# Software-pipelining the layer-norm statistics (mean, centering, squaring, variance) of the linear-attention preamble across its batch loop

A Trainium2 kernel in raw Bass, reviewed for correctness before it was run.

## The reference

~~~python
import numpy as np
import jax
import jax.numpy as jnp
def _softmax(x, axis=-1):
    return jax.nn.softmax(x, axis=axis)
def _gelu(x):
    return jax.nn.gelu(x, approximate=True)
def _silu(x):
    return jax.nn.silu(x)
def _sigmoid(x):
    return jax.nn.sigmoid(x)
def _layernorm(x, axis=-1, eps=1e-05):
    m = jnp.mean(x, axis=axis, keepdims=True)
    v = jnp.var(x, axis=axis, keepdims=True)
    return (x - m) / jnp.sqrt(v + eps)
def _scatter_add(tgt, idx, src, axis=0):
    return tgt.at[idx].add(src)
def _segment_sum(src, seg, n):
    return jax.ops.segment_sum(src, seg, n)
kernel_name = 'mk_recurrent_d1_jaxref_r8_69c168'
def setup_inputs(seed: int=0):
    np.random.seed(seed)
    _w = jnp.asarray
    def _L0_attn_setup():
        import jax, jax.numpy as jnp
        import numpy as np
        DIM = 128
        HEADS = 16
        HEAD_DIM = DIM // HEADS
        B, S = (4, 512)
        key = jax.random.key(seed)
        ks = jax.random.split(key, 8)
        sc = 1.0 / np.sqrt(DIM)
        return {'x': jax.random.normal(ks[0], (B, S, DIM), dtype=jnp.float32), 'Wq': jax.random.normal(ks[1], (DIM, DIM), dtype=jnp.float32) * sc, 'Wk': jax.random.normal(ks[2], (DIM, DIM), dtype=jnp.float32) * sc, 'Wv': jax.random.normal(ks[3], (DIM, DIM), dtype=jnp.float32) * sc, 'Wp': jax.random.normal(ks[4], (DIM, DIM), dtype=jnp.float32) * sc, 'bp': jnp.zeros((DIM,), dtype=jnp.float32), 'conv_w': jax.random.normal(ks[5], (DIM, 3), dtype=jnp.float32) * (1.0 / np.sqrt(3.0)), 'conv_b': jnp.zeros((DIM,), dtype=jnp.float32)}
    _L0_attn_in = _L0_attn_setup()
    def _L0_ffn_setup():
        import jax, jax.numpy as jnp
        import numpy as np
        DIM = 128
        DEPTH = 6
        HEADS = 16
        DIM_HEAD = 64
        WINDOW = 32
        INNER = HEADS * DIM_HEAD
        DIM_INNER = int(DIM * 4 * 2 / 3)
        QK_SCALE = 8.0
        def shift_tokens(t):
            a, s = jnp.split(t, 2, -1)
            s = jnp.pad(s, ((0, 0), (1, 0), (0, 0)))[:, :-1]
            return jnp.concatenate([a, s], -1)
        def l2norm(t):
            return t / jnp.maximum(jnp.linalg.norm(t, axis=-1, keepdims=True), 1e-12)
        def rotate_half(x):
            x1, x2 = jnp.split(x, 2, -1)
            return jnp.concatenate([-x2, x1], -1)
        def rotary_tables(n):
            half = jnp.arange(0, DIM_HEAD, 2, dtype=jnp.float32)
            inv_freq = 1.0 / 10000.0 ** (half / DIM_HEAD)
            t = jnp.arange(n, dtype=jnp.float32)
            freqs = t[:, None] * inv_freq[None, :]
            freqs = jnp.concatenate([freqs, freqs], -1)
            base_scale = (half + 0.4 * DIM_HEAD) / (1.4 * DIM_HEAD)
            power = (t - n // 2) / (WINDOW // 2)
            scale = base_scale[None, :] ** power[:, None]
            scale = jnp.concatenate([scale, scale], -1)
            return (freqs, scale)
        def local_attention(q, k, v):
            b, h, n, d = q.shape
            w = WINDOW
            nw = n // w
            bq = q.reshape(b, h, nw, w, d)
            bk = k.reshape(b, h, nw, w, d)
            bv = v.reshape(b, h, nw, w, d)
            def look(t):
                p = jnp.pad(t, ((0, 0), (0, 0), (1, 0), (0, 0), (0, 0)))
                return jnp.concatenate([p[:, :, :nw], p[:, :, 1:]], axis=3)
            bk2, bv2 = (look(bk), look(bv))
            seq = jnp.arange(n).reshape(nw, w)
            seq_p = jnp.pad(seq, ((1, 0), (0, 0)), constant_values=-1)
            jt = jnp.concatenate([seq_p[:nw], seq_p[1:]], axis=1)
            it = seq[:, :, None]
            jb = jt[:, None, :]
            mask = (it < jb) | (it > jb + w) | (jb == -1)
            sim = jnp.einsum('bhwie,bhwje->bhwij', bq, bk2) * QK_SCALE
            sim = jnp.where(mask, -jnp.finfo(sim.dtype).max, sim)
            attn = jax.nn.softmax(sim, -1)
            out = jnp.einsum('bhwij,bhwje->bhwie', attn, bv2)
            return out.reshape(b, h, n, d)
        def attn_layer(x, Wqkv, qs, ksc, Wo):
            b, n, _ = x.shape
            qkv = x @ Wqkv
            q, k, v = jnp.split(qkv, 3, -1)
            sh = lambda t: t.reshape(b, n, HEADS, DIM_HEAD).transpose(0, 2, 1, 3)
            q, k, v = (sh(q), sh(k), sh(v))
            q = l2norm(q) * qs
            k = l2norm(k) * ksc
            freqs, scale = rotary_tables(n)
            cos, sin = (jnp.cos(freqs), jnp.sin(freqs))
            q = q * cos * scale + rotate_half(q) * sin * scale
            inv = 1.0 / scale
            k = k * cos * inv + rotate_half(k) * sin * inv
            out = local_attention(q, k, v)
            out = out.transpose(0, 2, 1, 3).reshape(b, n, INNER)
            return out @ Wo
        def ffn_layer(x, g, bln, W1, b1, W2, b2):
            mu = x.mean(-1, keepdims=True)
            var = ((x - mu) ** 2).mean(-1, keepdims=True)
            xn = (x - mu) / jnp.sqrt(var + 1e-05) * g + bln
            hg = xn @ W1 + b1
            a, gate = jnp.split(hg, 2, -1)
            return a * jax.nn.gelu(gate, approximate=False) @ W2 + b2
        key = jax.random.key(seed)
        ks = jax.random.split(key, 8)
        B, N = (2, 256)
        init = lambda k, shape: jax.random.normal(k, shape, jnp.float32) * 0.02
        return {'x': jax.random.normal(ks[0], (B, N, DIM), jnp.float32), 'Wqkv': init(ks[1], (DEPTH, DIM, 3 * INNER)), 'q_scale': jnp.ones((DEPTH, DIM_HEAD), jnp.float32), 'k_scale': jnp.ones((DEPTH, DIM_HEAD), jnp.float32), 'Wo': init(ks[2], (DEPTH, INNER, DIM)), 'ln_g': jnp.ones((DEPTH, DIM), jnp.float32), 'ln_b': jnp.zeros((DEPTH, DIM), jnp.float32), 'W1': init(ks[3], (DEPTH, DIM, 2 * DIM_INNER)), 'b1': jnp.zeros((DEPTH, 2 * DIM_INNER), jnp.float32), 'W2': init(ks[4], (DEPTH, DIM_INNER, DIM)), 'b2': jnp.zeros((DEPTH, DIM), jnp.float32)}
    _L0_ffn_in = _L0_ffn_setup()
    _d = {'L0_attn_x': _L0_attn_in['x'], 'L0_attn_Wq': _L0_attn_in['Wq'], 'L0_attn_Wk': _L0_attn_in['Wk'], 'L0_attn_Wv': _L0_attn_in['Wv'], 'L0_attn_Wp': _L0_attn_in['Wp'], 'L0_attn_bp': _L0_attn_in['bp'], 'L0_attn_conv_w': _L0_attn_in['conv_w'], 'L0_attn_conv_b': _L0_attn_in['conv_b'], 'L0_ffn_Wqkv': _L0_ffn_in['Wqkv'], 'L0_ffn_q_scale': _L0_ffn_in['q_scale'], 'L0_ffn_k_scale': _L0_ffn_in['k_scale'], 'L0_ffn_Wo': _L0_ffn_in['Wo'], 'L0_ffn_ln_g': _L0_ffn_in['ln_g'], 'L0_ffn_ln_b': _L0_ffn_in['ln_b'], 'L0_ffn_W1': _L0_ffn_in['W1'], 'L0_ffn_b1': _L0_ffn_in['b1'], 'L0_ffn_W2': _L0_ffn_in['W2'], 'L0_ffn_b2': _L0_ffn_in['b2']}
    _x0 = _d['L0_attn_x']
    _d['L0_attn_x'] = jax.random.normal(jax.random.fold_in(jax.random.key(seed), 1), (8, 256, 128), dtype=_x0.dtype)
    del _x0
    return _d
def reference(L0_attn_x, L0_attn_Wq, L0_attn_Wk, L0_attn_Wv, L0_attn_Wp, L0_attn_bp, L0_attn_conv_w, L0_attn_conv_b, L0_ffn_Wqkv, L0_ffn_q_scale, L0_ffn_k_scale, L0_ffn_Wo, L0_ffn_ln_g, L0_ffn_ln_b, L0_ffn_W1, L0_ffn_b1, L0_ffn_W2, L0_ffn_b2):
    def _L0_attn_ref(x, Wq, Wk, Wv, Wp, bp, conv_w, conv_b):
        import jax, jax.numpy as jnp
        import numpy as np
        DIM = 128
        HEADS = 16
        HEAD_DIM = DIM // HEADS
        B, S = (4, 512)
        b, s, d = x.shape
        def split_heads(t):
            return t.reshape(b, s, HEADS, HEAD_DIM).transpose(0, 2, 1, 3)
        q = split_heads(x @ Wq.T)
        k = split_heads(x @ Wk.T)
        v = split_heads(x @ Wv.T)
        q = jax.nn.elu(q) + 1.0
        k = jax.nn.elu(k) + 1.0
        kv_state = jnp.einsum('bhnd,bhne->bhde', k, v)
        k_state = k.sum(axis=2)
        attn_out = jnp.einsum('bhnd,bhde->bhne', q, kv_state)
        denom = jnp.maximum(jnp.einsum('bhnd,bhd->bhn', q, k_state), 1e-06)[..., None]
        attn_out = (attn_out / denom).transpose(0, 2, 1, 3).reshape(b, s, d)
        xp = jnp.pad(x, ((0, 0), (1, 1), (0, 0)))
        local = xp[:, :-2, :] * conv_w[:, 0] + xp[:, 1:-1, :] * conv_w[:, 1] + xp[:, 2:, :] * conv_w[:, 2] + conv_b
        return (attn_out + local) @ Wp.T + bp
    def _L0_ffn_ref(x, Wqkv, q_scale, k_scale, Wo, ln_g, ln_b, W1, b1, W2, b2):
        import jax, jax.numpy as jnp
        import numpy as np
        DIM = 128
        DEPTH = 6
        HEADS = 16
        DIM_HEAD = 64
        WINDOW = 32
        INNER = HEADS * DIM_HEAD
        DIM_INNER = int(DIM * 4 * 2 / 3)
        QK_SCALE = 8.0
        def shift_tokens(t):
            a, s = jnp.split(t, 2, -1)
            s = jnp.pad(s, ((0, 0), (1, 0), (0, 0)))[:, :-1]
            return jnp.concatenate([a, s], -1)
        def l2norm(t):
            return t / jnp.maximum(jnp.linalg.norm(t, axis=-1, keepdims=True), 1e-12)
        def rotate_half(x):
            x1, x2 = jnp.split(x, 2, -1)
            return jnp.concatenate([-x2, x1], -1)
        def rotary_tables(n):
            half = jnp.arange(0, DIM_HEAD, 2, dtype=jnp.float32)
            inv_freq = 1.0 / 10000.0 ** (half / DIM_HEAD)
            t = jnp.arange(n, dtype=jnp.float32)
            freqs = t[:, None] * inv_freq[None, :]
            freqs = jnp.concatenate([freqs, freqs], -1)
            base_scale = (half + 0.4 * DIM_HEAD) / (1.4 * DIM_HEAD)
            power = (t - n // 2) / (WINDOW // 2)
            scale = base_scale[None, :] ** power[:, None]
            scale = jnp.concatenate([scale, scale], -1)
            return (freqs, scale)
        def local_attention(q, k, v):
            b, h, n, d = q.shape
            w = WINDOW
            nw = n // w
            bq = q.reshape(b, h, nw, w, d)
            bk = k.reshape(b, h, nw, w, d)
            bv = v.reshape(b, h, nw, w, d)
            def look(t):
                p = jnp.pad(t, ((0, 0), (0, 0), (1, 0), (0, 0), (0, 0)))
                return jnp.concatenate([p[:, :, :nw], p[:, :, 1:]], axis=3)
            bk2, bv2 = (look(bk), look(bv))
            seq = jnp.arange(n).reshape(nw, w)
            seq_p = jnp.pad(seq, ((1, 0), (0, 0)), constant_values=-1)
            jt = jnp.concatenate([seq_p[:nw], seq_p[1:]], axis=1)
            it = seq[:, :, None]
            jb = jt[:, None, :]
            mask = (it < jb) | (it > jb + w) | (jb == -1)
            sim = jnp.einsum('bhwie,bhwje->bhwij', bq, bk2) * QK_SCALE
            sim = jnp.where(mask, -jnp.finfo(sim.dtype).max, sim)
            attn = jax.nn.softmax(sim, -1)
            out = jnp.einsum('bhwij,bhwje->bhwie', attn, bv2)
            return out.reshape(b, h, n, d)
        def attn_layer(x, Wqkv, qs, ksc, Wo):
            b, n, _ = x.shape
            qkv = x @ Wqkv
            q, k, v = jnp.split(qkv, 3, -1)
            sh = lambda t: t.reshape(b, n, HEADS, DIM_HEAD).transpose(0, 2, 1, 3)
            q, k, v = (sh(q), sh(k), sh(v))
            q = l2norm(q) * qs
            k = l2norm(k) * ksc
            freqs, scale = rotary_tables(n)
            cos, sin = (jnp.cos(freqs), jnp.sin(freqs))
            q = q * cos * scale + rotate_half(q) * sin * scale
            inv = 1.0 / scale
            k = k * cos * inv + rotate_half(k) * sin * inv
            out = local_attention(q, k, v)
            out = out.transpose(0, 2, 1, 3).reshape(b, n, INNER)
            return out @ Wo
        def ffn_layer(x, g, bln, W1, b1, W2, b2):
            mu = x.mean(-1, keepdims=True)
            var = ((x - mu) ** 2).mean(-1, keepdims=True)
            xn = (x - mu) / jnp.sqrt(var + 1e-05) * g + bln
            hg = xn @ W1 + b1
            a, gate = jnp.split(hg, 2, -1)
            return a * jax.nn.gelu(gate, approximate=False) @ W2 + b2
        for i in range(DEPTH):
            x = attn_layer(shift_tokens(x), Wqkv[i], q_scale[i], k_scale[i], Wo[i]) + x
            x = ffn_layer(shift_tokens(x), ln_g[i], ln_b[i], W1[i], b1[i], W2[i], b2[i]) + x
        return x
    x = L0_attn_x
    xn = _layernorm(x, axis=-1)
    s = _L0_attn_ref(xn, L0_attn_Wq, L0_attn_Wk, L0_attn_Wv, L0_attn_Wp, L0_attn_bp, L0_attn_conv_w, L0_attn_conv_b)
    g = _silu(_L0_ffn_ref(xn, L0_ffn_Wqkv, L0_ffn_q_scale, L0_ffn_k_scale, L0_ffn_Wo, L0_ffn_ln_g, L0_ffn_ln_b, L0_ffn_W1, L0_ffn_b1, L0_ffn_W2, L0_ffn_b2))
    x = x + s * g
    return x
_drawn_inputs = setup_inputs
def setup_inputs(seed=0):
    import zlib
    import numpy as np
    out = dict(_drawn_inputs(seed))
    spreads = {'L0_attn_bp': (0.0, 0.1),
     'L0_attn_conv_b': (0.0, 0.1),
     'L0_ffn_q_scale': (1.0, 0.6),
     'L0_ffn_k_scale': (1.0, 0.6),
     'L0_ffn_ln_g': (1.0, 0.6),
     'L0_ffn_ln_b': (0.0, 0.8),
     'L0_ffn_b1': (0.0, 0.8),
     'L0_ffn_b2': (0.0, 0.1)}
    factors = {'L0_attn_Wq': 6.454, 'L0_attn_Wk': 3.438, 'L0_ffn_W1': 3.175, 'L0_ffn_W2': 3.13}
    for name, (base, spread) in spreads.items():
        noise = np.random.default_rng([zlib.crc32(name.encode()), seed]).standard_normal(out[name].shape)
        drawn = base * np.exp(spread * noise) if base else spread * noise
        out[name] = jnp.asarray(drawn.astype(out[name].dtype))
    for name, factor in factors.items():
        out[name] = (out[name] * factor).astype(out[name].dtype)
    return out
~~~

## The kernel before

This version passed the check below.

Parts that the change does not touch are left out, as marked.

~~~python
from contextlib import ExitStack
import numpy as np
import concourse.bass as bass
from concourse import mybir
F32 = mybir.dt.float32
F32R = mybir.dt.float32r
BF16 = mybir.dt.bfloat16
ALU = mybir.AluOpType
ACT = mybir.ActivationFunctionType
AX = mybir.AxisListType.X
P = 128
BATCHES, TOKENS, DIM = 8, 256, 128
DEPTH, HEADS, HEAD, WINDOW = 6, 16, 64, 32
INNER = HEADS * HEAD
FF = DIM * 4 * 2 // 3
QK_SCALE = 8.0
ALL = BATCHES * TOKENS
TILES = TOKENS // P
OCTET = 8 * HEAD
PAIRS = OCTET // P
CHUNKS = INNER // P
UNITS = 4
STEPS = DEPTH * BATCHES
LAG = 3
SLICES = 8
SLICE = 3 * INNER // SLICES
FF_ROWS = [min(P, FF - P * i) for i in range((FF + P - 1) // P)]
FF_N = len(FF_ROWS)
MASKED = -1.0e30
SQ_SCALE = 2.0 ** 16
LN_EPS = 1e-5
LINEAR_HEAD = DIM // HEADS
PRE_DVE = ["center", "var", "newton_a", "newton_b", "rstd", "xn", "keep", "q_neg", "k_neg", "v_copy",
           "conv_mid", "conv_left", "conv_right", "q_feat", "k_feat", "kv_state", "k_state", "den",
           "den_inv", "attn", "mix"]
PRE_ACT = ["square", "ln", "rsqrt", "q_exp", "k_exp", "out"]
PRE_PE = ["mean", "var", "qkv", "state", "read", "out"]
def build(nc, x, wq, wk, wv, wp, bp, conv_w, conv_b, wqkv, q_scale, k_scale, wo, ln_g, ln_b, w1, b1, w2, b2,
          rotary, masks, eye, head_block, out):
    with ExitStack() as ctx:
        def sb(name, shape, dt=F32):
            return ctx.enter_context(nc.sbuf_tensor(name, shape, dt))
        def bank(name):
            return ctx.enter_context(nc.psum_tensor(name, [P, 512], F32))
        def sem(name):
            return ctx.enter_context(nc.semaphore(name))
        x_in = sb("x_in", [P, ALL])
        x_run = sb("x_run", [P, ALL])
        s_out = sb("s_out", [P, ALL])
        w_hi = sb("w_hi", [P, 2 * 3 * INNER], F32R)
        w_lo = sb("w_lo", [P, 2 * 3 * INNER], F32R)
        w_raw = sb("w_raw", [P, 2 * SLICE])
        wo_sb = sb("wo_sb", [P, CHUNKS, DIM])
        w1_sb = sb("w1_sb", [P, 2 * FF])
        w2_sb = sb("w2_sb", [P, FF_N, DIM])
        b1_sb = sb("b1_sb", [P, 2 * FF_N])
        b2_sb = sb("b2_sb", [P, 1])
        ln_sb = sb("ln_sb", [P, 2])
        table = sb("table", [P, DEPTH * 4 * TILES * HEAD])
        ident = sb("ident", [P, P])
        ident_b = sb("ident_b", [P, P], BF16)
        mask_b = sb("mask_b", [P, TILES, 512], BF16)
        mean_w = sb("mean_w", [P, P])
        xs_hi = sb("xs_hi", [P, TOKENS], F32R)
        xs_lo = sb("xs_lo", [P, TOKENS], F32R)
# ... lines 66 to 83 left out
        v_back = sb("v_back", [P, UNITS, OCTET])
        attn_t = sb("attn_t", [P, CHUNKS, TOKENS])
        x_mid = sb("x_mid", [P, 2 * TOKENS])
        xs = sb("xs", [P, TOKENS])
        xc = sb("xc", [P, TOKENS])
        lnt = sb("lnt", [P, 6, TOKENS])
        xn = sb("xn", [P, TOKENS])
        ff_a = sb("ff_a", [P, FF_N, TOKENS])
        ff_g = sb("ff_g", [P, FF_N, TOKENS])
        pre = qk_rot[:].rearrange("p a b c -> p (a b c)")
        wqt, wkvt, wpt = attn_t[:, 0, 0:P], attn_t[:, 1, :], attn_t[:, 2, 0:P]
        bp_sb, conv_sb, convb_sb = attn_t[:, 3, 0:1], attn_t[:, 3, 1:4], attn_t[:, 3, 4:5]
        block_sb = attn_t[:, 4, 0:P]
        ones = attn_t[:, 5, 0:P]
        qsc = attn_t[:, 6:8, :].rearrange("p a b -> p (a b)")
        ksc = prob[:, 0, 0:DEPTH * HEAD]
        rot_sb = squares[:, 0, 0:4 * TILES * HEAD]
        mask_f = qk[:, 0].rearrange("p a b -> p (a b)")
        ps_q, ps_k, ps_v, ps_qs, ps_tk, ps_po, ps_a, ps_f = (
            bank(n) for n in ("ps_q", "ps_k", "ps_v", "ps_qs", "ps_tk", "ps_po", "ps_a", "ps_f"))
        x_loaded, consts_loaded, raw_loaded, out_stored = sem("x_loaded"), sem("consts_loaded"), sem("raw_loaded"), sem("out_stored")
        wo_loaded, w1_loaded, w2_loaded, ln_loaded = (sem("wo_loaded_0"), sem("wo_loaded_1")), sem("w1_loaded"), sem("w2_loaded"), sem("ln_loaded")
        v_shifted = [sem(f"v_shifted_{j}") for j in range(UNITS)]
        memset_done, zeros_ready = sem("memset_done"), sem("zeros_ready")
        consts_ready, table_ready, w_split, w_rounded = sem("consts_ready"), sem("table_ready"), sem("w_split"), sem("w_rounded")
        pre_pe, pre_act, pre_dve = sem("pre_pe"), sem("pre_act"), sem("pre_dve")
        pool_passed = sem("pool_passed")
        x_ready, xs_rounded, xs_ready = sem("x_ready"), sem("xs_rounded"), sem("xs_ready")
        q_done, k_done, v_done = sem("q_done"), sem("k_done"), sem("v_done")
        tq_done, tk_done, pt_done, s_done, o_done = sem("tq_done"), sem("tk_done"), sem("pt_done"), sem("s_done"), sem("o_done")
        wo_half_done, wo_done, mean_done, var_done, ff1_done, ff2_done = sem("wo_half_done"), sem("wo_done"), sem("mean_done"), sem("var_done"), sem("ff1_done"), sem("ff2_done")
        q_squared, k_squared, v_copied, q_turned, k_turned, p_turned, exp_done, attn_copied = (
            sem(n) for n in ("q_squared", "k_squared", "v_copied", "q_turned", "k_turned", "p_turned", "exp_done", "attn_copied"))
        ssq_logged, rn_started, ln_squared, ln_logged, ln_started, ff1_copied, gelu_done, silu_exp = (
            sem(n) for n in ("ssq_logged", "rn_started", "ln_squared", "ln_logged", "ln_started", "ff1_copied", "gelu_done", "silu_exp"))
        q_scaled, k_scaled, ssq_done, ssq_clamped, rn_step, rnorm_done = (
            sem(n) for n in ("q_scaled", "k_scaled", "ssq_done", "ssq_clamped", "rn_step", "rnorm_done"))
        max_done, sub_done, sum_done, inv_done = sem("max_done"), sem("sub_done"), sem("sum_done"), sem("inv_done")
        xs_shifted, mid_done, centered, var_ready, ln_step, xn_ready, ff_mixed, final, final_step = (
            sem(n) for n in ("xs_shifted", "mid_done", "centered", "var_ready", "ln_step", "xn_ready", "ff_mixed", "final", "final_step"))
        q_added, k_added, q_normed, k_normed, p_normed = (
            sem(n) for n in ("q_added", "k_added", "q_normed", "k_normed", "p_normed"))
        CONSTS = 16 * 16
        def live(u):
            return not isinstance(u, int) or 0 <= u < UNITS * STEPS
        def live_batch(m):
            return not isinstance(m, int) or 0 <= m < STEPS
        def wait(eng, s, value):
            if not isinstance(value, int) or value > 0:
                eng.wait_ge(s, value)
        def columns(m):
            if isinstance(m, int):
                return slice(m % BATCHES * TOKENS, m % BATCHES * TOKENS + TOKENS)
# ... lines 137 to 139 left out
        def iterations(eng, body, last_layer_differs=False):
            for n in range(LAG):
                body(n)
            if last_layer_differs:
                with eng.Fori(LAG, (DEPTH - 1) * BATCHES) as n:
                    body(n)
                with eng.Fori((DEPTH - 1) * BATCHES, STEPS - 1) as n:
                    body(n, True)
                body(STEPS - 1)
            else:
# ... lines 150 to 163 left out
        def _(sp):
            for b in range(BATCHES):
                sp.dma_start(x_in[:, columns(b)], x[:, columns(b)]).then_inc(x_loaded, 16)
            for dst, src in ((rot_sb, rotary), (qsc[:, 0:DEPTH * HEAD], q_scale.partition_broadcast(P)),
                             (ksc, k_scale.partition_broadcast(P)), (wqt, wq), (wkvt[:, 0:P], wk),
                             (wkvt[:, P:2 * P], wv), (wpt, wp), (bp_sb, bp), (conv_sb, conv_w), (convb_sb, conv_b),
                             (block_sb, head_block), (ident[:], eye), (mask_f, masks)):
                sp.dma_start(dst, src).then_inc(consts_loaded, 16)
# ... lines 172 to 212 left out
            for k in range(2, SLICES):
                load_slice(k)
            def body(n, b=3, l=0, slices=True):
                if slices:
                    load_slice(n + SLICES)
# ... lines 218 to 243 left out
            for b in range(BATCHES):
                wait(sp, final, b + 1)
                sp.dma_start(out[:, columns(b)], s_out[:, columns(b)]).then_inc(out_stored, 16)
            sp.wait_ge(out_stored, 16 * BATCHES)
        @block.gpsimd
        def _(pool):
# ... lines 250 to 271 left out
            def split_slice(k):
# ... lines 273 to 278 left out
                passed()
                nc.gpsimd.tensor_tensor(w_lo[:, to], raw, w_hi[:, to].bitcast(F32), ALU.subtract).then_inc(w_split, 1)
            for k in range(SLICES):
                split_slice(k)
# ... lines 283 to 302 left out
                pool.wait_ge(gelu_done, m + 1)
                nc.gpsimd.tensor_tensor(ff_a[:], ff_a[:], ff_g[:], ALU.mult).then_inc(ff_mixed, 1)
            def body(n, last_layer=False):
                split = n < (DEPTH - 1) * BATCHES if isinstance(n, int) else not last_layer
                for j in range(UNITS):
                    u = UNITS * n + j
                    if live(u - 2):
                        divide(u - 2, j % 2)
                    if live(u):
                        add_halves(u, j % 2)
                    if j == 1 and live_batch(n - 3):
                        ff_gate(n - 3)
                    if j == 2 and split:
                        wait(pool, v_done, UNITS * n)
                        split_slice(n + SLICES)
                    if live(u):
                        normalise(u, j % 2)
            iterations(pool, body, last_layer_differs=True)
        @block.tensor
        def _(pe):
            def mm(o, lhs, rhs, start, stop, **kw):
                return nc.tensor.matmul(o, lhs, rhs, start=start, stop=stop, **kw)
            pe.wait_ge(x_loaded, 16 * BATCHES)
            pe.wait_ge(consts_ready, 1)
            pe.wait_ge(memset_done, 1)
            with pe.Fori(0, BATCHES) as b:
                def dve(step):
                    pe.wait_ge(pre_dve, b * len(PRE_DVE) + PRE_DVE.index(step) + 1)
                def act(step, ago=0):
                    pe.wait_ge(pre_act, b * len(PRE_ACT) + PRE_ACT.index(step) + 1)
                xn_b = pre[:, 0:TOKENS]
                mm(ps_q[:, 0:TOKENS], mean_w[:], x_in[:, columns(b)], True, True).then_inc(pre_pe, 1)
                act("square")
                mm(ps_k[:, 0:TOKENS], mean_w[:], pre[:, 512:768], True, True).then_inc(pre_pe, 1)
                dve("xn")
                mm(ps_qs[:, 0:TOKENS], wqt, xn_b, True, True)
                for t in range(TILES):
                    last = mm(ps_tk[:, 256 * t:256 * t + 256], pre[:, P * t:P * t + P], wkvt, True, True)
                last.then_inc(pre_pe, 1)
                dve("k_feat")
                kf = pre[:, 1024:1280]
                vf = pre[:, 1280:1536]
                for t in range(TILES):
                    mm(ps_v[:, 0:P], kf[:, P * t:P * t + P], vf[:, P * t:P * t + P], t == 0, t == TILES - 1)
                for t in range(TILES):
                    last = mm(ps_v[:, P:2 * P], kf[:, P * t:P * t + P], ones, t == 0, t == TILES - 1)
                last.then_inc(pre_pe, 1)
                dve("k_state")
                qf = pre[:, 768:1024]
                mm(ps_a[:, 0:TOKENS], lnt[:, 0, 0:P], qf, True, True)
                mm(ps_a[:, TOKENS:2 * TOKENS], lnt[:, 1, 0:P], qf, True, True).then_inc(pre_pe, 1)
                dve("mix")
                mm(ps_f[:, 0:TOKENS], wpt, lnt[:, 5, :], True, True).then_inc(pre_pe, 1)
                act("out")
            def turn_qk(u, i, s):
                ps, normed, read, done = ((ps_qs, q_normed, sub_done, tq_done), (ps_tk, k_normed, k_turned, tk_done))[i]
                wait(pe, read, u)
                pe.wait_ge(normed, u + 1)
                for c in range(PAIRS):
                    last = nc.tensor.transpose(ps[:, P * c:P * c + P], qk[:, s, i, P * c:P * c + P], ident[:])
                last.then_inc(done, 1)
            def turn_p(u, s):
                wait(pe, attn_copied, u)
                pe.wait_ge(p_normed, u + 1)
                for c in range(PAIRS):
                    last = nc.tensor.transpose(ps_po[:, P * c:P * c + P], prob[:, s, P * c:P * c + P], ident[:])
                last.then_inc(pt_done, 1)
            def project(n, j, i, ps, free, done):
                u = UNITS * n + j
                octet, tile = j // 2, j % 2
                if j == 0 and i == 0:
                    pe.wait_ge(xs_ready, n + 1)
                    pe.wait_ge(w_split, n // BATCHES * SLICES + SLICES)
                wait(pe, free, u)
                toks = slice(P * tile, P * tile + P)
                cols = span(n // BATCHES % 2 * (3 * INNER) + i * INNER + octet * OCTET, OCTET)
                mm(ps[:], xs_hi[:, toks], w_hi[:, cols], True, False)
                mm(ps[:], xs_hi[:, toks], w_lo[:, cols], False, False)
                mm(ps[:], xs_lo[:, toks], w_hi[:, cols], False, True).then_inc(done, 1)
            def scores(u, j, s):
                octet, tile = j // 2, j % 2
                pe.wait_ge(q_turned, u + 1)
                pe.wait_ge(k_turned, u + 1)
                mm(ps_qs[:], ident_b[:], mask_b[:, tile, :], True, True)
                for odd in range(2):
                    for c in range(PAIRS):
                        for half in range(2):
                            w = 2 * half + odd
                            g = 2 * c + half
                            last = mm(ps_qs[64 * odd:64 * odd + 64, 64 * g:64 * g + 64],
                                      q_bd[:, s, 4 * c + w].rearrange("p a b -> p (a b)"),
                                      k_t[:, octet, c, WINDOW * (4 * tile + w):WINDOW * (4 * tile + w) + 64],
                                      False, True, skip_group_check=True)
                last.then_inc(s_done, 1)
            def values(u, n, j, s):
                pe.wait_ge(p_turned, u + 1)
                pe.wait_ge(v_shifted[j], (n + 1) * (32 if j % 2 else 16))
                for head in range(2):
                    for c in range(PAIRS):
                        for odd in range(2):
                            v = v_own if odd else v_back
                            o = ps_po[64 * head:64 * head + 64, P * c:P * c + P].rearrange(
                                "p (h o q) -> p h o q", h=2, o=2)[:, :, odd, :]
                            last = mm(o, v[:, j, 64 * (2 * c + head):64 * (2 * c + head) + 64],
                                      p_bd[:, s, 4 * c + 2 * odd + head].rearrange("p a b -> p (a b)"), True, True,
                                      skip_group_check=True)
                last.then_inc(o_done, 1)
            def out_projection(m, h):
# ... lines 411 to 414 left out
                for c in range(CHUNKS // 2):
                    c += h * CHUNKS // 2
                    last = mm(ps_a[:, 0:TOKENS], wo_sb[:, c, :], attn_t[:, c, :], c == 0, c == CHUNKS - 1)
                last.then_inc((wo_half_done, wo_done)[h], 1)
            def ln_mean(m):
                pe.wait_ge(xs_shifted, 2 * m + 2)
                mm(ps_a[:, TOKENS:2 * TOKENS], mean_w[:], xs[:], True, True).then_inc(mean_done, 1)
            def ln_variance(m):
                pe.wait_ge(ln_squared, m + 1)
                wait(pe, ff1_copied, FF_N * m)
                mm(ps_f[:, 0:TOKENS], mean_w[:], lnt[:, 0, :], True, True).then_inc(var_done, 1)
            def ff_up(m, i):
                rows = FF_ROWS[i]
# ... lines 428 to 431 left out
                else:
                    pe.wait_ge(ff1_copied, FF_N * m + i)
                mm(ps_f[0:rows, 0:TOKENS], w1_sb[:, P * i:P * i + rows], xn[:], True, True)
                mm(ps_f[0:rows, TOKENS:2 * TOKENS], w1_sb[:, FF + P * i:FF + P * i + rows], xn[:], True, True
                   ).then_inc(ff1_done, 1)
            def ff_down(m):
# ... lines 438 to 441 left out
                for i, rows in enumerate(FF_ROWS):
                    last = mm(ps_f[:, 0:TOKENS], w2_sb[0:rows, i, :], ff_a[0:rows, i, :], i == 0, i == FF_N - 1)
                last.then_inc(ff2_done, 1)
            def body(n):
                for j in range(UNITS):
                    u = UNITS * n + j
                    for i, ps, free, done in ((0, ps_q, q_squared, q_done), (1, ps_k, k_squared, k_done)):
                        if live(u):
                            project(n, j, i, ps, free, done)
# ... lines 451 to 455 left out
                            ff_down(n - 3)
                        if i == 0 and j == 3 and live_batch(n - 2):
                            ff_up(n - 2, 1)
                        if live(u - 1):
                            turn_qk(u - 1, i, (j - 1) % 2)
                    if live(u):
                        project(n, j, 2, ps_v, v_copied, v_done)
                    if live(u - 2):
                        turn_p(u - 2, j % 2)
                    if j == 1 and live_batch(n - 1):
                        out_projection(n - 1, 0)
                    if live(u - 1):
                        scores(u - 1, (j - 1) % UNITS, (j - 1) % 2)
                    if j == 0 and live_batch(n - 3):
                        ff_up(n - 3, 2)
                    if j == 2 and live_batch(n - 2):
                        ff_up(n - 2, 0)
                    if j == 3 and live_batch(n - 1):
                        out_projection(n - 1, 1)
                    if live(u - 2):
                        values(u - 2, n if j >= 2 else n - 1, (j - 2) % UNITS, j % 2)
            iterations(pe, body)
        @block.scalar
        def _(act):
            nc.scalar.preload_act_table_set("natural_log_exp_and_others")
            with act.Fori(0, BATCHES) as b:
                def dve(step):
                    act.wait_ge(pre_dve, b * len(PRE_DVE) + PRE_DVE.index(step) + 1)
                def own(step):
                    act.wait_ge(pre_act, b * len(PRE_ACT) + PRE_ACT.index(step) + 1)
                dve("center")
                nc.scalar.activation(pre[:, 512:768], pre[:, 256:512], ACT.Square).then_inc(pre_act, 1)
                dve("var")
                nc.scalar.activation(lnt[:, 2, :], lnt[:, 3, :], ACT.Ln).then_inc(pre_act, 1)
                own("ln")
                nc.scalar.activation(lnt[:, 4, :], lnt[:, 2, :], ACT.Exp, scale=-0.5).then_inc(pre_act, 1)
                dve("q_neg")
                nc.scalar.activation(pre[:, 1536:1792], pre[:, 1536:1792], ACT.Exp).then_inc(pre_act, 1)
                dve("k_neg")
                nc.scalar.activation(pre[:, 1792:2048], pre[:, 1792:2048], ACT.Exp).then_inc(pre_act, 1)
                act.wait_ge(pre_pe, (b + 1) * len(PRE_PE))
                nc.scalar.activation(s_out[:, columns(b)], ps_f[:, 0:TOKENS], ACT.Identity,
                                     bias=bp_sb).then_inc(pre_act, 1)
            def copy(o, i):
                return nc.scalar.copy(o, i)
            def squares_of(u, i, s):
                wait(act, ssq_done, 2 * (u - 2) + i + 1)
                act.wait_ge((q_scaled, k_scaled)[i], u + 1)
                nc.scalar.activation(squares[:, s, OCTET * i:OCTET * i + OCTET], (ps_q, ps_k)[i][:], ACT.Square
                                     ).then_inc((q_squared, k_squared)[i], 1)
            def keep_v(u, j):
                wait(act, o_done, u - 2)
                act.wait_ge(v_done, u + 1)
                copy(v_own[:, j, :], ps_v[:]).then_inc(v_copied, 1)
            def keep_turned(u, j, s):
                octet, tile = j // 2, j % 2
                wait(act, s_done, u - 1)
                act.wait_ge(tq_done, u + 1)
                for h in range(2):
                    rows = slice(64 * h, 64 * h + 64)
                    last = copy(q_bd[rows, s, :, h, :], ps_qs[rows, :].rearrange("p (g q) -> p g q", q=WINDOW))
                last.then_inc(q_turned, 1)
                act.wait_ge(tk_done, u + 1)
                copy(k_t[:, octet, :, WINDOW + P * tile:WINDOW + P * tile + P],
                     ps_tk[:].rearrange("p (c t) -> p c t", t=P)).then_inc(k_turned, 1)
            def keep_p(u, s):
                wait(act, o_done, u - 1)
                act.wait_ge(pt_done, u + 1)
# ... lines 524 to 538 left out
            def ln_square(m):
                act.wait_ge(centered, m + 1)
                nc.scalar.activation(lnt[:, 0, :], xc[:], ACT.Square).then_inc(ln_squared, 1)
            def ln_start(m):
                act.wait_ge(var_ready, m + 1)
# ... lines 544 to 546 left out
            def ff_copy(m, i):
                rows = FF_ROWS[i]
                act.wait_ge(ff1_done, FF_N * m + i + 1)
                if i == 0:
                    wait(act, ff2_done, m)
                    act.wait_ge(w1_loaded, m // BATCHES * 32 + 32)
                nc.scalar.activation(ff_a[0:rows, i, :], ps_f[0:rows, 0:TOKENS], ACT.Identity,
                                     bias=b1_sb[0:rows, i:i + 1])
                nc.scalar.activation(ff_g[0:rows, i, :], ps_f[0:rows, TOKENS:2 * TOKENS], ACT.Identity,
                                     bias=b1_sb[0:rows, FF_N + i:FF_N + i + 1]).then_inc(ff1_copied, 1)
            def gelu(m):
                act.wait_ge(ff1_copied, FF_N * (m + 1))
                nc.scalar.activation(ff_g[:].rearrange("p a b -> p (a b)"),
                                     ff_g[:].rearrange("p a b -> p (a b)"), ACT.Gelu).then_inc(gelu_done, 1)
            def silu_start(b):
                act.wait_ge(x_ready, STEPS + b + 1)
                nc.scalar.activation(silu_e[:, columns(b)], x_run[:, columns(b)],
                                     ACT.Exp, scale=-1.0).then_inc(silu_exp, 1)
            def body(n):
# ... lines 566 to 589 left out
                    if live(u - 1):
                        act.wait_ge(sub_done, u)
                        nc.scalar.activation(prob[:, (j - 1) % 2, :], prob[:, (j - 1) % 2, :], ACT.Exp,
                                             scale=QK_SCALE).then_inc(exp_done, 1)
                    if live(u):
                        keep_v(u, j)
                    if live(u - 2):
                        keep_attention(u - 2, n if j >= 2 else n - 1, (j - 2) % UNITS)
                    if j == 0 and live_batch(n - 3):
                        gelu(n - 3)
                    for b in silu_at(n, j):
                        silu_start(b)
            iterations(act, body)
        @block.vector
        def _(dve):
            V = nc.vector
            V.memset(mean_w[:], 1.0 / P)
            V.memset(ones, 1.0)
            V.memset(xs_hi[64:P, 0:1].bitcast(F32), 0.0)
            V.memset(xs_lo[64:P, 0:1].bitcast(F32), 0.0)
            V.memset(xs[64:P, 0:1], 0.0).then_inc(memset_done, 1)
            dve.wait_ge(consts_loaded, 16 * 13)
            V.tensor_copy(ident_b[:], ident[:])
            V.tensor_copy(mask_b[:].rearrange("p a b -> p (a b)"), mask_f).then_inc(consts_ready, 1)
            dve.wait_ge(x_loaded, 16 * BATCHES)
            with dve.Fori(0, BATCHES) as b:
                def step(name, ins):
                    ins.then_inc(pre_dve, 1)
                def own(name):
                    dve.wait_ge(pre_dve, b * len(PRE_DVE) + PRE_DVE.index(name) + 1)
                def pe(name):
                    dve.wait_ge(pre_pe, b * len(PRE_PE) + PRE_PE.index(name) + 1)
                def act(name):
                    dve.wait_ge(pre_act, b * len(PRE_ACT) + PRE_ACT.index(name) + 1)
                xn_b, xc_b = pre[:, 0:256], pre[:, 256:512]
                q_f, k_f, v_f = pre[:, 768:1024], pre[:, 1024:1280], pre[:, 1280:1536]
                q_e, k_e = pre[:, 1536:1792], pre[:, 1792:2048]
                kv = ps_tk[:].rearrange("p (t c) -> p t c", t=TILES)
                def tiled(t):
                    return t.rearrange("p (t c) -> p t c", t=TILES)
                var, r0 = lnt[:, 3, :], lnt[:, 4, :]
                pe("mean")
                step("center", V.tensor_tensor(xc_b, x_in[:, columns(b)], ps_q[:, 0:TOKENS], ALU.subtract))
                pe("var")
                step("var", V.tensor_scalar(var, ps_k[:, 0:TOKENS], LN_EPS, None, ALU.add))
                act("rsqrt")
                own("var")
                step("newton_a", V.scalar_tensor_tensor(out=lnt[:, 2, :], in0=var, scalar=-0.5, in1=r0,
                                                        op0=ALU.mult, op1=ALU.mult))
                own("newton_a")
                step("newton_b", V.tensor_tensor(lnt[:, 5, :], lnt[:, 2, :], r0, ALU.mult))
                own("newton_b")
                step("rstd", V.scalar_tensor_tensor(out=lnt[:, 2, :], in0=lnt[:, 5, :], scalar=1.5, in1=r0,
                                                    op0=ALU.add, op1=ALU.mult))
                own("rstd")
                step("xn", V.tensor_tensor(xn_b, xc_b, lnt[:, 2, :], ALU.mult))
                own("xn")
                step("keep", V.tensor_copy(x_run[:, columns(b)], xn_b))
                pe("qkv")
                step("q_neg", V.tensor_scalar(q_e, ps_qs[:, 0:TOKENS], 0.0, None, ALU.min))
                step("k_neg", V.tensor_scalar(tiled(k_e), kv[:, :, 0:P], 0.0, None, ALU.min))
                step("v_copy", V.tensor_copy(tiled(v_f), kv[:, :, P:2 * P]))
                mix = lnt[:, 2, :]
                step("conv_mid", V.tensor_scalar(mix, xn_b, conv_sb[:, 1:2], convb_sb, ALU.mult, ALU.add))
                own("conv_mid")
                step("conv_left", V.scalar_tensor_tensor(out=mix[:, 1:TOKENS], in0=xn_b[:, 0:TOKENS - 1],
                                                         scalar=conv_sb[:, 0:1], in1=mix[:, 1:TOKENS],
                                                         op0=ALU.mult, op1=ALU.add))
                own("conv_left")
                step("conv_right", V.scalar_tensor_tensor(out=mix[:, 0:TOKENS - 1], in0=xn_b[:, 1:TOKENS],
                                                          scalar=conv_sb[:, 2:3], in1=mix[:, 0:TOKENS - 1],
                                                          op0=ALU.mult, op1=ALU.add))
                act("q_exp")
                step("q_feat", V.scalar_tensor_tensor(out=q_f, in0=ps_qs[:, 0:TOKENS], scalar=0.0, in1=q_e,
                                                      op0=ALU.max, op1=ALU.add))
                act("k_exp")
                step("k_feat", V.scalar_tensor_tensor(out=tiled(k_f), in0=kv[:, :, 0:P], scalar=0.0, in1=tiled(k_e),
                                                      op0=ALU.max, op1=ALU.add))
                pe("state")
                step("kv_state", V.tensor_tensor(lnt[:, 0, 0:P], ps_v[:, 0:P], block_sb, ALU.mult))
                step("k_state", V.tensor_tensor(lnt[:, 1, 0:P], ps_v[:, P:2 * P], block_sb, ALU.mult))
                pe("read")
                step("den", V.tensor_scalar(lnt[:, 3, :], ps_a[:, TOKENS:2 * TOKENS], 1e-6, None, ALU.max))
                own("den")
                step("den_inv", V.reciprocal(lnt[:, 4, :], lnt[:, 3, :]))
                own("den_inv")
                step("attn", V.tensor_tensor(lnt[:, 3, :], ps_a[:, 0:TOKENS], lnt[:, 4, :], ALU.mult))
                own("attn")
                own("conv_right")
                step("mix", V.tensor_tensor(lnt[:, 5, :], lnt[:, 3, :], mix, ALU.add))
                dve.wait_ge(pre_act, (b + 1) * len(PRE_ACT))
            V.sem_inc(x_ready, BATCHES)
            def heads(t):
                return t.rearrange("p (h d) -> p h d", d=HEAD)
            def halves(t):
                return t.rearrange("p (h a c) -> p h a c", a=2, c=HEAD // 2)
            def round_x(n):
                dve.wait_ge(x_ready, n + 1)
                wait(dve, v_done, UNITS * n)
                b = n % BATCHES * TOKENS
                low, high = slice(0, TOKENS), slice(1, TOKENS)
                V.tensor_copy(xs_hi[0:64, low], x_run[0:64, span(b, TOKENS)])
                V.tensor_copy(xs_hi[64:P, high], x_run[64:P, span(b, TOKENS - 1)]).then_inc(xs_rounded, 1)
                dve.wait_ge(xs_rounded, n + 1)
                V.tensor_tensor(xs_lo[0:64, low], x_run[0:64, span(b, TOKENS)], xs_hi[0:64, low].bitcast(F32), ALU.subtract)
                V.tensor_tensor(xs_lo[64:P, high], x_run[64:P, span(b, TOKENS - 1)],
                                xs_hi[64:P, high].bitcast(F32), ALU.subtract).then_inc(xs_ready, 1)
            def rotate(n, j):
                u = UNITS * n + j
                s = j % 2
                tile = j % 2
                wait(dve, tk_done, u - 1)
                for i, ps, done, scaled, added in ((0, ps_q, q_done, q_scaled, q_added),
                                                   (1, ps_k, k_done, k_scaled, k_added)):
                    wait(dve, added, u - 1)
                    dve.wait_ge(done, u + 1)
# ... lines 706 to 735 left out
            def less_max(u, s):
                dve.wait_ge(max_done, u + 1)
                wait(dve, pt_done, u - 1)
                V.tensor_tensor(heads(prob[:, s, :]), heads(ps_qs[:]),
                                row_max[:, s, :].unsqueeze(2).to_broadcast([P, 8, HEAD]),
                                ALU.subtract).then_inc(sub_done, 1)
            def sums(u, s):
                dve.wait_ge(exp_done, u + 1)
# ... lines 744 to 754 left out
            def keep_mid(m):
                V.tensor_tensor(x_mid[:, span(m % 2 * TOKENS, TOKENS)], x_run[:, columns(m)],
                                ps_a[:, 0:TOKENS], ALU.add).then_inc(mid_done, 1)
            def ln_center(m):
                dve.wait_ge(mean_done, m + 1)
                dve.wait_ge(xs_shifted, 2 * m + 2)
                V.tensor_tensor(xc[:], xs[:], ps_a[:, TOKENS:2 * TOKENS], ALU.subtract).then_inc(centered, 1)
            def ln_var(m):
                dve.wait_ge(var_done, m + 1)
                V.tensor_scalar(lnt[:, 1, :], ps_f[:, 0:TOKENS], LN_EPS, -0.5, ALU.add, ALU.mult).then_inc(var_ready, 1)
            def ln_refine(m):
                dve.wait_ge(ln_started, m + 1)
# ... lines 767 to 775 left out
            def ln_scale(m):
                dve.wait_ge(ln_step, 4 * m + 4)
                wait(dve, ff1_done, FF_N * m)
                dve.wait_ge(ln_loaded, m // BATCHES * 32 + 32)
                V.tensor_scalar(xn[:], lnt[:, 4, :], ln_sb[:, 0:1], ln_sb[:, 1:2], ALU.mult, ALU.add).then_inc(xn_ready, 1)
            def after_ff(m):
                dve.wait_ge(ff2_done, m + 1)
                dve.wait_ge(w2_loaded, m // BATCHES * 32 + 32)
                V.scalar_tensor_tensor(out=x_run[:, columns(m)], in0=ps_f[:, 0:TOKENS], scalar=b2_sb[:, 0:1],
                                       in1=x_mid[:, span(m % 2 * TOKENS, TOKENS)], op0=ALU.add, op1=ALU.add).then_inc(x_ready, 1)
            def silu(b):
                c = columns(b)
                e = silu_e[:, c]
                dve.wait_ge(silu_exp, b + 1)
# ... lines 790 to 794 left out
                dve.wait_ge(final_step, 4 * b + 3)
                V.tensor_tensor(e, e, s_out[:, c], ALU.mult).then_inc(final_step, 1)
                dve.wait_ge(final_step, 4 * b + 4)
                V.tensor_tensor(s_out[:, c], e, x_in[:, c], ALU.add).then_inc(final, 1)
            def body(n):
                for j in range(UNITS):
# ... lines 801 to 870 left out
def kernel(**inputs):
# ... lines 872 to 896 left out
    aps = [nc.dram_tensor("in_" + k, v.shape, mybir.dt.from_np(v.dtype), kind="ExternalInput").ap()
           for k, v in arrays.items()]
    out = nc.dram_tensor("out", (P, ALL), F32, kind="ExternalOutput").ap()
# ... lines 900 to 904 left out
~~~

## The change

The preamble loop over eight batches computed each batch's mean, centered input, square and variance at the top of its own trip, so three engines waited on one another in a chain. The change starts these four steps for batch `b + 1` inside trip `b`, in the shadow of the attention read, with a prologue for batch 0 and four semaphores of their own. The output activation stays at the end of ScalarE's trip, now after the square for batch `b + 1`, and the full joins on it at the end of each trip are dropped. The last trip computes statistics for a wrapped batch 0 that nobody uses.

~~~diff
--- before.py
+++ after.py
@@ -29,13 +29,13 @@
 MASKED = -1.0e30
 SQ_SCALE = 2.0 ** 16
 LN_EPS = 1e-5
 LINEAR_HEAD = DIM // HEADS
-PRE_DVE = ["center", "var", "newton_a", "newton_b", "rstd", "xn", "keep", "q_neg", "k_neg", "v_copy",
+PRE_DVE = ["var", "newton_a", "newton_b", "rstd", "xn", "keep", "q_neg", "k_neg", "v_copy",
            "conv_mid", "conv_left", "conv_right", "q_feat", "k_feat", "kv_state", "k_state", "den",
            "den_inv", "attn", "mix"]
-PRE_ACT = ["square", "ln", "rsqrt", "q_exp", "k_exp", "out"]
-PRE_PE = ["mean", "var", "qkv", "state", "read", "out"]
+PRE_ACT = ["ln", "rsqrt", "q_exp", "k_exp"]
+PRE_PE = ["qkv", "state", "read", "out"]
 def build(nc, x, wq, wk, wv, wp, bp, conv_w, conv_b, wqkv, q_scale, k_scale, wo, ln_g, ln_b, w1, b1, w2, b2,
           rotary, masks, eye, head_block, out):
     with ExitStack() as ctx:
         def sb(name, shape, dt=F32):
@@ -105,8 +105,10 @@
         wo_loaded, w1_loaded, w2_loaded, ln_loaded = (sem("wo_loaded_0"), sem("wo_loaded_1")), sem("w1_loaded"), sem("w2_loaded"), sem("ln_loaded")
         v_shifted = [sem(f"v_shifted_{j}") for j in range(UNITS)]
         memset_done, zeros_ready = sem("memset_done"), sem("zeros_ready")
         consts_ready, table_ready, w_split, w_rounded = sem("consts_ready"), sem("table_ready"), sem("w_split"), sem("w_rounded")
+        pre_mean, pre_centered, pre_squared, pre_var = (
+            sem(n) for n in ("pre_mean", "pre_centered", "pre_squared", "pre_var"))
         pre_pe, pre_act, pre_dve = sem("pre_pe"), sem("pre_act"), sem("pre_dve")
         pool_passed = sem("pool_passed")
         x_ready, xs_rounded, xs_ready = sem("x_ready"), sem("xs_rounded"), sem("xs_ready")
         q_done, k_done, v_done = sem("q_done"), sem("k_done"), sem("v_done")
@@ -324,17 +326,19 @@
                 return nc.tensor.matmul(o, lhs, rhs, start=start, stop=stop, **kw)
             pe.wait_ge(x_loaded, 16 * BATCHES)
             pe.wait_ge(consts_ready, 1)
             pe.wait_ge(memset_done, 1)
+            def pre_mean_of(b):
+                mm(ps_q[:, 0:TOKENS], mean_w[:], x_in[:, columns(b)], True, True).then_inc(pre_mean, 1)
+            def pre_var_of(b):
+                pe.wait_ge(pre_squared, b + 1)
+                mm(ps_k[:, 0:TOKENS], mean_w[:], pre[:, 512:768], True, True).then_inc(pre_var, 1)
+            pre_mean_of(0)
+            pre_var_of(0)
             with pe.Fori(0, BATCHES) as b:
                 def dve(step):
                     pe.wait_ge(pre_dve, b * len(PRE_DVE) + PRE_DVE.index(step) + 1)
-                def act(step, ago=0):
-                    pe.wait_ge(pre_act, b * len(PRE_ACT) + PRE_ACT.index(step) + 1)
                 xn_b = pre[:, 0:TOKENS]
-                mm(ps_q[:, 0:TOKENS], mean_w[:], x_in[:, columns(b)], True, True).then_inc(pre_pe, 1)
-                act("square")
-                mm(ps_k[:, 0:TOKENS], mean_w[:], pre[:, 512:768], True, True).then_inc(pre_pe, 1)
                 dve("xn")
                 mm(ps_qs[:, 0:TOKENS], wqt, xn_b, True, True)
                 for t in range(TILES):
                     last = mm(ps_tk[:, 256 * t:256 * t + 256], pre[:, P * t:P * t + P], wkvt, True, True)
@@ -346,15 +350,16 @@
                     mm(ps_v[:, 0:P], kf[:, P * t:P * t + P], vf[:, P * t:P * t + P], t == 0, t == TILES - 1)
                 for t in range(TILES):
                     last = mm(ps_v[:, P:2 * P], kf[:, P * t:P * t + P], ones, t == 0, t == TILES - 1)
                 last.then_inc(pre_pe, 1)
+                pre_mean_of(b + 1)
                 dve("k_state")
                 qf = pre[:, 768:1024]
                 mm(ps_a[:, 0:TOKENS], lnt[:, 0, 0:P], qf, True, True)
                 mm(ps_a[:, TOKENS:2 * TOKENS], lnt[:, 1, 0:P], qf, True, True).then_inc(pre_pe, 1)
+                pre_var_of(b + 1)
                 dve("mix")
                 mm(ps_f[:, 0:TOKENS], wpt, lnt[:, 5, :], True, True).then_inc(pre_pe, 1)
-                act("out")
             def turn_qk(u, i, s):
                 ps, normed, read, done = ((ps_qs, q_normed, sub_done, tq_done), (ps_tk, k_normed, k_turned, tk_done))[i]
                 wait(pe, read, u)
                 pe.wait_ge(normed, u + 1)
@@ -477,26 +482,30 @@
             iterations(pe, body)
         @block.scalar
         def _(act):
             nc.scalar.preload_act_table_set("natural_log_exp_and_others")
+            def linear_out(b):
+                act.wait_ge(pre_pe, (b + 1) * len(PRE_PE))
+                nc.scalar.activation(s_out[:, columns(b)], ps_f[:, 0:TOKENS], ACT.Identity, bias=bp_sb)
+            def pre_square(b):
+                act.wait_ge(pre_centered, b + 1)
+                nc.scalar.activation(pre[:, 512:768], pre[:, 256:512], ACT.Square).then_inc(pre_squared, 1)
+            pre_square(0)
             with act.Fori(0, BATCHES) as b:
                 def dve(step):
                     act.wait_ge(pre_dve, b * len(PRE_DVE) + PRE_DVE.index(step) + 1)
                 def own(step):
                     act.wait_ge(pre_act, b * len(PRE_ACT) + PRE_ACT.index(step) + 1)
-                dve("center")
-                nc.scalar.activation(pre[:, 512:768], pre[:, 256:512], ACT.Square).then_inc(pre_act, 1)
                 dve("var")
                 nc.scalar.activation(lnt[:, 2, :], lnt[:, 3, :], ACT.Ln).then_inc(pre_act, 1)
                 own("ln")
                 nc.scalar.activation(lnt[:, 4, :], lnt[:, 2, :], ACT.Exp, scale=-0.5).then_inc(pre_act, 1)
                 dve("q_neg")
                 nc.scalar.activation(pre[:, 1536:1792], pre[:, 1536:1792], ACT.Exp).then_inc(pre_act, 1)
                 dve("k_neg")
                 nc.scalar.activation(pre[:, 1792:2048], pre[:, 1792:2048], ACT.Exp).then_inc(pre_act, 1)
-                act.wait_ge(pre_pe, (b + 1) * len(PRE_PE))
-                nc.scalar.activation(s_out[:, columns(b)], ps_f[:, 0:TOKENS], ACT.Identity,
-                                     bias=bp_sb).then_inc(pre_act, 1)
+                pre_square(b + 1)
+                linear_out(b)
             def copy(o, i):
                 return nc.scalar.copy(o, i)
             def squares_of(u, i, s):
                 wait(act, ssq_done, 2 * (u - 2) + i + 1)
@@ -611,8 +620,12 @@
             dve.wait_ge(consts_loaded, 16 * 13)
             V.tensor_copy(ident_b[:], ident[:])
             V.tensor_copy(mask_b[:].rearrange("p a b -> p (a b)"), mask_f).then_inc(consts_ready, 1)
             dve.wait_ge(x_loaded, 16 * BATCHES)
+            def pre_center(b):
+                dve.wait_ge(pre_mean, b + 1)
+                V.tensor_tensor(pre[:, 256:512], x_in[:, columns(b)], ps_q[:, 0:TOKENS], ALU.subtract).then_inc(pre_centered, 1)
+            pre_center(0)
             with dve.Fori(0, BATCHES) as b:
                 def step(name, ins):
                     ins.then_inc(pre_dve, 1)
                 def own(name):
@@ -627,11 +640,9 @@
                 kv = ps_tk[:].rearrange("p (t c) -> p t c", t=TILES)
                 def tiled(t):
                     return t.rearrange("p (t c) -> p t c", t=TILES)
                 var, r0 = lnt[:, 3, :], lnt[:, 4, :]
-                pe("mean")
-                step("center", V.tensor_tensor(xc_b, x_in[:, columns(b)], ps_q[:, 0:TOKENS], ALU.subtract))
-                pe("var")
+                dve.wait_ge(pre_var, b + 1)
                 step("var", V.tensor_scalar(var, ps_k[:, 0:TOKENS], LN_EPS, None, ALU.add))
                 act("rsqrt")
                 own("var")
                 step("newton_a", V.scalar_tensor_tensor(out=lnt[:, 2, :], in0=var, scalar=-0.5, in1=r0,
@@ -667,8 +678,9 @@
                                                       op0=ALU.max, op1=ALU.add))
                 pe("state")
                 step("kv_state", V.tensor_tensor(lnt[:, 0, 0:P], ps_v[:, 0:P], block_sb, ALU.mult))
                 step("k_state", V.tensor_tensor(lnt[:, 1, 0:P], ps_v[:, P:2 * P], block_sb, ALU.mult))
+                pre_center(b + 1)
                 pe("read")
                 step("den", V.tensor_scalar(lnt[:, 3, :], ps_a[:, TOKENS:2 * TOKENS], 1e-6, None, ALU.max))
                 own("den")
                 step("den_inv", V.reciprocal(lnt[:, 4, :], lnt[:, 3, :]))
@@ -676,9 +688,8 @@
                 step("attn", V.tensor_tensor(lnt[:, 3, :], ps_a[:, 0:TOKENS], lnt[:, 4, :], ALU.mult))
                 own("attn")
                 own("conv_right")
                 step("mix", V.tensor_tensor(lnt[:, 5, :], lnt[:, 3, :], mix, ALU.add))
-                dve.wait_ge(pre_act, (b + 1) * len(PRE_ACT))
             V.sem_inc(x_ready, BATCHES)
             def heads(t):
                 return t.rearrange("p (h d) -> p h d", d=HEAD)
             def halves(t):
~~~

## The check

The check is the build for the chip, then a run in the instruction-level simulator with its race detector on. The run must end, and the outputs must be finite and agree with the reference within bounds. The ways it can end:

A. it passes
B. a data race: two accesses to the same memory (SBUF, PSUM or DRAM) that nothing orders, a PSUM bank conflict among them
C. a semaphore race: a wait that different increments can meet, or an increment or clear that is not ordered with a wait and can change what the wait sees
D. deadlock or hang: instructions wait on each other for ever, whether the build finds the cycle, the simulator stops, or the run times out
E. NaN or inf turns up in an output or on the way
F. wrong values: finite, but they differ from the reference by more than the check allows
G. a read of memory that was never written or still holds another tile's data, or an access out of bounds
H. the build refuses the kernel: no space, an operand or instruction that the hardware rules do not allow, or a check of the builder such as low-precision accumulation
I. the chip stops the program with an error

## The review, before the run

**Counts.** `PRE_DVE` now has 20 names and the loop makes 20 `step` calls in that order. `PRE_ACT` has 4 names and 4 increments; `linear_out` has none. `PRE_PE` has 4 names and 4 increments. `pre_mean`, `pre_centered`, `pre_squared` and `pre_var` each reach 9 (one prologue, eight trips). Their waits reach 9, except `pre_var`, whose last wait is 8. Its ninth increment cannot precede that wait: it needs `pre_center(8)`, which follows the wait on VectorE.

**Deadlock.**
- Prologue: PE mean(0), DVE center(0), ACT square(0), PE var(0). DVE reaches center(0) without needing anything later from PE.
- In trip b, PE issues `pre_mean_of(b + 1)` after the state matmuls with no further wait. DVE centers after `k_state`, and ACT squares after `k_exp`.
- PE issues `pre_var_of(b + 1)` after the read matmuls, which need only `k_state`. ACT's `linear_out(b)` comes after the square, so it cannot block it. There is no cycle.

**Reused buffers.**
- `ps_q`: mean(b+1) overwrites what center(b) read. PE has passed `dve("k_feat")` of trip b, which is later than center(b) on DVE.
- `ps_k`: var(b+1) waits for `pre_squared`, hence for center(b+1), which DVE issues after its `var` read in trip b.
- `pre[:, 256:512]`: center(b+1) follows `xn`(b), already awaited by `own("xn")`. It also follows ACT's square(b), through `dve.wait_ge(pre_var, b + 1)`.
- `pre[:, 512:768]`: square(b+1) follows PE's read of square(b) by the same wait and `pre_centered`.
- `ps_f`: out(b+1) waits for `dve("mix")`. That mix follows `act("rsqrt")` of trip b+1, which ACT issues after `linear_out(b)`, so PE's dropped `act("out")` is replaced.
- `lnt[:, 5, :]`: `newton_b`(b+1) follows the same `act("rsqrt")`, hence `linear_out(b)`, hence PE's out(b).
- `lnt[:, 2, :]` and `lnt[:, 4, :]`: ACT overwrites them in trip b+1 only after `linear_out(b)`, which implies mix(b).
- `lnt[:, 0:2]`, `ps_a`, `ps_v`, `ps_qs`, `ps_tk`: the `pe("read")`, `pe("state")`, `dve("xn")`, `dve("k_feat")` and `dve("k_state")` waits remain.

**Least trusted place.** `step("var", ...)` of trip b+1 writes `lnt[:, 3, :]`, which mix(b) reads on the same engine. The removed `dve.wait_ge(pre_act, ...)` used to separate them; the `pre_var` wait does not cover mix(b). This is only write-after-read on the in-order VectorE. The earlier write by `attn` is closed by `own("attn")`. The VectorE skill page warns of same-engine read-after-write and says the next operation waits for the pipe to empty. Only a detector that demands a semaphore for same-engine write-after-read would object.

**Leaving the loop.**
- `V.sem_inc(x_ready, BATCHES)` can now fire before mix(7), out(7) and `linear_out(7)` finish. The x_ready waits shown are `round_x`, which needs `x_run`, and the much later `silu_start`. The `keep` copies are covered by `own("attn")`.
- The first `project` follows `xs_ready`, later than center(8), so `ps_q` is free. Var(8) precedes it on PE.
- `rotate` waits for `q_done` before using the projections, so PE's and ACT's last uses of `pre` (the `qk_rot` storage) are over.
- The visible `ps_f` reuse starts with `ln_variance`, after `ln_squared` from ACT, later than `linear_out(7)`.
- `s_out` has no increment of its own, but `silu_exp` comes from a later ACT instruction. `ff_copy` already relies on ACT completing in order.

**Indices and numerics.** In trip 7 the wrap in `columns(8)` should select batch 0, which is initialised and in bounds. The register branch is not shown, but the main loop already uses it with shifted indices. Arithmetic, dtypes and accumulation groups are unchanged. Four more semaphores bring the visible total to about 84, below the 256 on the core, of which some are reserved.

Chances: A 81%, B 10%, C 2%, D 2%, E 0.5%, F 2%, G 0.5%, H 1.5%, I 0.5%.

Forecast: A.

## The result

The version failed with a data race.

~~~text
RaceCondition: Single-core race (core 0)
WRITE(lnt) without proper synchronization with prior op READ(lnt) which is DVE instruction #29, but this WRITE is only synchronized with DVE instructions through #28.
Prior Instruction I-3063 : DVE TensorTensor wait:S[pre_dve]>=R[DVE_tmp_3060] out=[dt.float32@lnt_set+1280:[[1536, 128], [1, 256]]] in=[dt.float32@lnt_set+768:[[1536, 128], [1, 256]], dt.float32@lnt_set+512:[[1536, 128], [1, 256]]] op=AluOpType.add  update:S[pre_dve]++1
Current Instruction I-2975 : DVE TensorScalarPtr wait:S[pre_var]>=R[DVE_tmp_2972] out=[dt.float32@lnt_set+768:[[1536, 128], [1, 256]]] in=[dt.float32@ps_k_set:[[512, 128], [1, 256]], 0.00001] op0=AluOpType.add reverse0=False op1=AluOpType.bypass reverse1=False apply_transpose=False is_tensor_scalar_addr=False is_scalar_tensor_tensor=False is_tensor_tensor_scan=False negate_second_output=False  update:S[pre_dve]++1
~~~

## The repair

A later version passed the same check. Against the failing version:

~~~diff
--- before.py
+++ after.py
@@ -683,18 +683,19 @@
                 pe("read")
                 step("den", V.tensor_scalar(lnt[:, 3, :], ps_a[:, TOKENS:2 * TOKENS], 1e-6, None, ALU.max))
                 own("den")
                 step("den_inv", V.reciprocal(lnt[:, 4, :], lnt[:, 3, :]))
                 own("den_inv")
                 step("attn", V.tensor_tensor(lnt[:, 3, :], ps_a[:, 0:TOKENS], lnt[:, 4, :], ALU.mult))
                 own("attn")
                 own("conv_right")
                 step("mix", V.tensor_tensor(lnt[:, 5, :], lnt[:, 3, :], mix, ALU.add))
+                own("mix")
             V.sem_inc(x_ready, BATCHES)
             def heads(t):
                 return t.rearrange("p (h d) -> p h d", d=HEAD)
             def halves(t):
                 return t.rearrange("p (h a c) -> p h a c", a=2, c=HEAD // 2)
             def round_x(n):
                 dve.wait_ge(x_ready, n + 1)
                 wait(dve, v_done, UNITS * n)
                 b = n % BATCHES * TOKENS
~~~

## Why

**The two accesses.** `mix` ends VectorE's trip with `V.tensor_tensor(lnt[:, 5, :], lnt[:, 3, :], mix, ALU.add)`, which reads `lnt[:, 3, :]`. The first VectorE compute instruction of the next trip is `step("var", V.tensor_scalar(var, ps_k[:, 0:TOKENS], LN_EPS, None, ALU.add))`, and `var` is `lnt[:, 3, :]`. A slice of `lnt` holds 256 elements, so slice 3 starts at 768. The message shows `lnt_set+768` as an input of the prior instruction and as the output of the current one.

**The instruction numbers.** Count VectorE's compute instructions from 1, leaving waits out.
- The five memsets are 1 to 5, the two copies are 6 and 7, and `pre_center(0)` is 8.
- In trip 0, `var` is 9 and `k_state`, the sixteenth step, is 24.
- `pre_center(1)` is 25, `den` is 26, `den_inv` is 27, `attn` is 28 and `mix` is 29.

The prior operation `#29` is therefore `mix` of trip 0, and the write is `var` of trip 1. The bound `#28` is `attn`, which VectorE had already awaited with `own("attn")` before it issued `mix`.

**Why nothing orders them.** `var` of trip 1 waits with `dve.wait_ge(pre_var, b + 1)`, that is for `pre_var` to reach 2. That increment comes from `pre_var_of(b + 1)`, which PE issues in trip 0 before `dve("mix")`. It waits for `pre_squared`, which ACT raises in `pre_square(b + 1)`, before `linear_out(b)`. ACT waits for `pre_centered`, which VectorE raises in `pre_center(b + 1)`, instruction 25. Nothing on this chain depends on the completion of `mix`. The next wait that does is `act("rsqrt")`: ACT issues that activation after `linear_out(b)`, which needs PE's output matmul and so `mix`. It stands after `var`, which is too late.

**What used to order them.** Before the change each trip ended with `dve.wait_ge(pre_act, (b + 1) * len(PRE_ACT))`. ACT's last increment followed its wait on all of PE's increments. PE's last increment followed `dve("mix")`. The removed wait therefore implied that `mix` had completed.

**The repair.** Its only added line is `own("mix")`. `mix` has index 19 among 20 names, so the line waits for `pre_dve` to reach 20(b + 1), the value that exactly this `mix` produces on completion. VectorE cannot issue the next `var` before the read has ended. This cures the missing order, because a real semaphore wait now stands between the read and the write. Of the old join it restores the completion of `mix`, which `lnt[:, 3, :]` needed. VectorE still need not wait for PE's output matmul or ACT's output activation at the end of a trip, so the overlap across the loop is kept.

The repaired version passed the same check. The wrapped batch 0, the dropped `act("out")` and the uncounted `linear_out` therefore drew no complaint there.

**Not settled.** The run stopped at the first race and gave no output values. It does not show whether the write would ever have changed what `mix` read.

## On a chip

Harm on a chip is not shown: both instructions run in order on one engine and walk 256 elements upward, and the measured stale results in the Trainium skill's "VectorE: DVE Perf Modes" are reads after writes, not this write after a read. The same page says that an instruction which is not held can start before the earlier one has drained, so program order alone is not a stated guarantee either.

## The review in hindsight

The review found the exact pair and wrote that "the `pre_var` wait does not cover mix(b)". It then dismissed it with "This is only write-after-read on the in-order VectorE", and forecast A with B at 10%. The assumption left unchecked was that program order on one engine would satisfy the race detector, although no line of code closed the gap.

Its support was a partial reading of the page: it kept the statement that the next operation waits for the pipe to empty and left out that one which is not held starts earlier.

The code gave the warning. In the preamble as it stood, every reuse of an `lnt` slice by VectorE was covered by a completion wait. For example, `attn` overwrites `lnt[:, 3, :]`, which `den_inv` reads, and `own("den_inv")` stands between them. `var` against `mix` had the end-of-trip wait on `pre_act`, which the change deleted with nothing in its place. The review listed replacements for the dropped join at `ps_f` and at other `lnt` slices, but had none for slice 3.

## What to carry to other kernels

When a join at the end of a loop trip is removed, list every buffer that the next trip writes, and find a remaining or new wait that implies the last reader of each has completed. Include readers on the same engine: here the race detector refused a VectorE write after a VectorE read that no semaphore wait covered. A wait on work started early for the next trip need not prove anything about instructions issued after that work began, so follow its chain back to the instruction where it really begins.
